# A change to a kernel

A Trainium2 kernel in raw Bass. Each change is traced through the code before it is run; then its result is given, and at the end why.

## The inputs

The reference program's inputs, by name, type and shape:

~~~text
L0_attn_x: float32 [2, 1024, 128]
L0_attn_Wq: float32 [128, 128]
L0_attn_Wk: float32 [128, 128]
L0_attn_Wv: float32 [128, 128]
L0_attn_Wf: float32 [128, 128]
L0_attn_bf: float32 [128]
L0_attn_Wg: float32 [128, 128]
L0_attn_Wout: float32 [128, 128]
L0_attn_gamma: float32 [128]
L0_attn_beta: float32 [128]
L0_ffn_W1: float32 [512, 128]
L0_ffn_b1: float32 [512]
L0_ffn_W2: float32 [128, 512]
L0_ffn_b2: float32 [128]
L1_attn_W_attn: float32 [128, 256]
L1_attn_b_attn: float32 [256]
L1_attn_W_k2: float32 [128, 128]
L1_attn_b_k2: float32 [128]
L1_attn_W_proj: float32 [128, 128]
L1_attn_b_proj: float32 [128]
L1_ffn_Wr: float32 [8, 128]
L1_ffn_br: float32 [8]
L1_ffn_W1: float32 [8, 512, 128]
L1_ffn_b1: float32 [8, 512]
L1_ffn_W2: float32 [8, 128, 512]
L1_ffn_b2: float32 [8, 128]
L2_attn_ln_gamma: float32 [128]
L2_attn_ln_beta: float32 [128]
L2_attn_Wq: float32 [128, 1024]
L2_attn_Wk: float32 [128, 1024]
L2_attn_Wv: float32 [128, 1024]
L2_attn_Wo: float32 [1024, 128]
L2_ffn_w_up: float32 [512, 128]
L2_ffn_w_down: float32 [128, 512]
L3_attn_lmlg: float32 [128]
L3_attn_theta: float32 [128]
L3_attn_last_conv_init: float32 [128]
L3_ffn_norm_g: float32 [128]
L3_ffn_norm_b: float32 [128]
L3_ffn_slot_g: float32 [128]
L3_ffn_slot_b: float32 [128]
L3_ffn_scale: float32 [1]
L3_ffn_slot_embeds: float32 [16, 64, 128]
L3_ffn_Wg: float32 [16, 128, 256]
L3_ffn_bg: float32 [16, 256]
L3_ffn_Wu: float32 [16, 128, 256]
L3_ffn_bu: float32 [16, 256]
L3_ffn_Wd: float32 [16, 256, 128]
L3_ffn_bd: float32 [16, 128]
~~~

## The kernel

This version passes the check below. Parts that the changes do not touch are left out, as marked.

~~~python
from contextlib import ExitStack
import numpy as np
import concourse.bass as bass
from concourse import mybir
F32 = mybir.dt.float32
F32R = mybir.dt.float32r
BF16 = mybir.dt.bfloat16
ALU = mybir.AluOpType
ACT = mybir.ActivationFunctionType
AX = mybir.AxisListType.X
P = 128
D = 128
BATCH, SEQ = 2, 1024
TOK = BATCH * SEQ
NT = TOK // P
TPB = SEQ // P
CH = 512
NCH = TOK // CH
TPC = CH // P
DFF = 4 * D
MFF = DFF // P
# ... lines 22 to 24 left out
ds = bass.ds
class Stage:
# ... lines 27 to 35 left out
    def sb(self, name, shape, dt=F32):
        return self.stack.enter_context(self.nc.sbuf_tensor(f"{self.name}_{name}", shape, dt))
    def ps(self, name, shape, dt=F32):
        return self.stack.enter_context(self.nc.psum_tensor(f"{self.name}_{name}", shape, dt))
    def sem(self, name):
        self.sems.append(self.nc.alloc_semaphore(name=f"{self.name}_{name}"))
        return self.sems[-1]
class Chain:
    def __init__(self, eng, sem, first=0):
        self.eng, self.sem, self.first, self.n = eng, sem, first, 0
# ... lines 46 to 62 left out
def wait(eng, sem, value):
    if not (isinstance(value, int) and value <= 0):
        eng.wait_ge(sem, at_turn(value))
# ... lines 66 to 70 left out
def normalise(nc, C, name, src, dst, dstT=None, again=None, gamma=None, beta=None, columns=None, tiles=NT):
    HALF = tiles // 2
    with Stage(nc, name) as S:
# ... lines 74 to 78 left out
        turned = S.ps("turned", [P, tiles // TPC, CH])
# ... lines 80 to 132 left out
                def _(pe):
                    for g in range(tiles // TPC):
                        pe.wait_ge(normed, g + 1)
                        for k in range(TPC):
                            mm = pe.transpose(turned[:, g, k * P:(k + 1) * P], dst[:, g * TPC + k, :], C.ident[:, :])
                        mm.then_inc(turned_ok, 1)
                @block.scalar
                def _(act):
                    for g in range(tiles // TPC):
                        act.wait_ge(turned_ok, g + 1)
                        at = slice(g * CH, (g + 1) * CH)
                        if columns is None:
                            act.copy(dstT[:, at], turned[:, g, :]).then_inc(stored, 1)
                        else:
                            act.activation(dstT[:, at], turned[:, g, :], ACT.Identity, bias=columns[:, 1:2],
                                           scale=columns[:, 0:1]).then_inc(stored, 1)
def begin(nc, C, I, E, blank, weights, pairs, X):
    NW = 2 * len(weights)
    with Stage(nc, "begin") as S:
        raw = S.sb("raw", [P, NW, DFF])
# ... lines 153 to 161 left out
        turned = S.ps("turned", [P, NW, DFF])
# ... lines 163 to 243 left out
            def _(act):
                for k, (W1, W2, floor, up, down) in enumerate(weights):
                    act.wait_ge(turned_ok, 2 * k + 1)
                    act.copy(up[:, :], turned[:, 2 * k, :])
            @block.tensor
            def _(pe):
                pe.wait_ge(made, 3)
                pe.wait_ge(summed, NW)
                pe.matmul(total[:, 0:NW], C.ones[:, :], rows[:, :], start=True, stop=True).then_inc(totalled, 1)
                for w in range(NW):
                    pe.wait_ge(signed_ok, w + 1)
                    for m in range(MFF):
                        mm = pe.transpose(turned[:, w, m * P:(m + 1) * P], sign[:, w, m * P:(m + 1) * P], C.ident[:, :])
                    mm.then_inc(turned_ok, 1)
def ffn(nc, C, name, X, xnT, up, down, b1, b2, fetch=None):
    with Stage(nc, name) as S:
        xT = [S.sb(f"xT_{part}", [P, TOK], F32R) for part in ("high", "low")]
        whole = S.sb("whole", [P, MFF, CH])
        hidden = [[S.sb(f"hidden{k}_{part}", [P, MFF, CH], F32R) for part in ("high", "low")] for k in range(2)]
        outT = [S.sb(f"outT{k}", [P, CH]) for k in range(2)]
        p_up = S.ps("p_up", [P, MFF, CH])
        p_down = S.ps("p_down", [P, CH])
        p_turn = S.ps("p_turn", [P, CH])
        up_ready = S.sem("up_ready")
# ... lines 268 to 271 left out
        with nc.Block() as block:
            if fetch is not None:
                @block.sync
                def _(sp):
                    fetch(sp)
            @block.tensor
            def _(pe):
# ... lines 279 to 286 left out
                def turn(c):
                    wait(pe, out_copied, c + 1)
                    wait(pe, added, c)
                    for t in range(TPC):
                        mm = pe.transpose(p_turn[:, t * P:(t + 1) * P], outT[c % 2][:, t * P:(t + 1) * P], C.ident[:, :])
                    mm.then_inc(turned_ok, 1)
# ... lines 293 to 325 left out
            def _(dve):
# ... lines 327 to 332 left out
                def split(c):
                    at = slice(c * CH, (c + 1) * CH)
                    wait(dve, x_high, c + 1)
                    dve.tensor_tensor(xT[1][:, at], xnT[:, at], xT[0][:, at].bitcast(F32), ALU.subtract).then_inc(x_split, 1)
                split(0)
                split(1)
                for c in range(NCH):
                    for m in range(MFF):
                        wait(dve, high_done, c * MFF + m + 1)
# ... lines 342 to 347 left out
                    dve.tensor_scalar(outT[c % 2][:, :], p_down[:, :], b2, None, ALU.add).then_inc(out_copied, 1)
# ... lines 349 to 351 left out
def ffn_rms(nc, C, name, X, xnT, up, down, fetch=None):
    G = NT // TPC
    with Stage(nc, name) as S:
        xT = [S.sb(f"xT_{part}", [P, TOK], F32R) for part in ("high", "low")]
        whole = [S.sb(f"whole{k}", [P, DFF]) for k in range(3)]
        square = [S.sb(f"square{k}", [P, DFF]) for k in range(2)]
        turned = [S.sb(f"turned{k}", [P, DFF]) for k in range(2)]
        sums, root, scale = S.sb("sums", [P, NT]), S.sb("root", [P, NT]), S.sb("scale", [P, NT])
        p_up = [S.ps(f"p_up{k}", [P, CH]) for k in range(2)]
        p_turn = [S.ps(f"p_turn{k}", [P, CH]) for k in range(2)]
        p_out = [S.ps(f"p_out{k}", [P, CH]) for k in range(2)]
        x_high, x_low = S.sem("x_high"), S.sem("x_low")
        up_ready, gelu_done, squared = S.sem("up_ready"), S.sem("gelu_done"), S.sem("squared")
        turn_ready, copied, down_done, added = S.sem("turn_ready"), S.sem("copied"), S.sem("down_done"), S.sem("added")
        own_pool, scale_ready = S.sem("own_pool"), S.sem("scale_ready")
        with nc.Block() as block:
            if fetch is not None:
                @block.sync
                def _(sp):
                    fetch(sp)
            @block.tensor
            def _(pe):
                def up_product(n):
# ... lines 375 to 378 left out
                    mm.then_inc(up_ready, 1)
                def turn(n):
                    wait(pe, gelu_done, n + 1)
                    wait(pe, copied, n - 1)
                    for m in range(MFF):
                        mm = pe.transpose(p_turn[n % 2][:, m * P:(m + 1) * P], whole[n % 3][:, m * P:(m + 1) * P], C.ident[:, :])
                    mm.then_inc(turn_ready, 1)
# ... lines 386 to 401 left out
            def _(act):
                def split(c):
                    at = slice(c * CH, (c + 1) * CH)
                    act.copy(xT[0][:, at], xnT[:, at]).then_inc(x_high, 1)
                def gelu(n):
                    wait(act, up_ready, n + 1)
                    wait(act, turn_ready, n - 2)
                    wait(act, squared, n - 2)
                    act.activation(whole[n % 3][:, :], p_up[n % 2][:, :], ACT.Gelu).then_inc(gelu_done, 1)
                def sum_squares(n):
                    wait(act, gelu_done, n + 1)
                    act.activation(square[n % 2][:, :], whole[n % 3][:, :], ACT.Square, accum_out=sums[:, n:n + 1]).then_inc(squared, 1)
# ... lines 414 to 423 left out
            def _(pool):
                chain = Chain(pool, own_pool)
                for g in range(G):
                    at = slice(g * TPC, (g + 1) * TPC)
                    wait(pool, squared, (g + 1) * TPC)
                    chain.step(pool.tensor_scalar(root[:, at], sums[:, at], 1.0 / DFF, None, ALU.mult))
                    chain.step(pool.tensor_tensor(root[:, at], root[:, at], C.half[:, 0:TPC], ALU.pow))
                    chain.step(pool.tensor_scalar(root[:, at], root[:, at], RMS_EPS, 2.0, ALU.add, ALU.mult))
                    pool.tensor_tensor(scale[:, at], root[:, at], C.neg_one[:, 0:TPC], ALU.pow).then_inc(scale_ready, 1)
            @block.vector
            def _(dve):
                def split(c):
                    at = slice(c * CH, (c + 1) * CH)
                    wait(dve, x_high, c + 1)
                    dve.tensor_tensor(xT[1][:, at], xnT[:, at], xT[0][:, at].bitcast(F32), ALU.subtract).then_inc(x_low, 1)
                def copy_turned(n):
                    wait(dve, turn_ready, n + 1)
                    wait(dve, down_done, n - 1)
                    dve.tensor_copy(turned[n % 2][:, :], p_turn[n % 2][:, :]).then_inc(copied, 1)
# ... lines 443 to 465 left out
def fetch_scan(sp, I, G):
    for n in G.W:
        sp.dma_start(G.W[n][:, :], I[f"L0_attn_{n}"]).then_inc(G.loaded, 16)
    sp.dma_start(G.bf[:, :], I["L0_attn_bf"].unsqueeze(1)).then_inc(G.loaded, 16)
    sp.dma_start(G.gamma[:, :], I["L0_attn_gamma"].partition_broadcast(P)).then_inc(G.loaded, 16)
    sp.dma_start(G.beta[:, :], I["L0_attn_beta"].partition_broadcast(P)).then_inc(G.loaded, 16)
# ... lines 472 to 480 left out
                def _(dve):
                    dve.wait_ge(G.loaded, 16 * 9)
                    for j in range(HD):
                        for rep, w in ((krep_w, W["Wk"]), (qrep_w, W["Wq"])):
                            dve.tensor_copy(rep[:, j, :].rearrange("p (h i) -> p h i", i=HD),
                                            w[:, j:D:HD].unsqueeze(2).to_broadcast([P, H, HD]))
# ... lines 487 to 489 left out
def scan_over_tokens(nc, C, S, W, bf, krep_w, qrep_w, xnT, mixed):
# ... lines 491 to 497 left out
    p_out = S.ps("p_out", [P, SEQ])
# ... lines 499 to 506 left out
    with nc.Block() as block:
# ... lines 508 to 544 left out
        def _(act):
            with act.Fori(0, BATCH) as b:
                act.wait_ge(vk_done, b * HD)
                act.wait_ge(v_ready, b + 1)
                act.copy(vT[:, :], p_k[0][:, :]).then_inc(v_stored, 1)
                act.wait_ge(f_ready, b + 1)
                act.activation(gT[:, :], p_q[:, :], ACT.Sigmoid, bias=bf[:, 0:1]).then_inc(g_stored, 1)
                act.wait_ge(summed, (b + 1) * HD)
                act.copy(mixed[:, ds(b * TPB, TPB), :], p_out[:, :].rearrange("p (t d) -> p t d", d=D)
                         ).then_inc(out_stored, 1)
# ... lines 555 to 572 left out
def gate_and_project(nc, C, X, xnT, mixed, Wg, Wout):
    G = NT // TPC
    with Stage(nc, "gate") as S:
# ... lines 576 to 579 left out
        p_turn = S.ps("p_turn", [P, 2, CH])
        p_proj = S.ps("p_proj", [P, 2, CH])
        gate_ready, gate_done = S.sem("gate_ready"), S.sem("gate_done")
        gated_done, turned, turned_stored = S.sem("gated_done"), S.sem("turned"), S.sem("turned_stored")
        projected, added = S.sem("projected"), S.sem("added")
        with nc.Block() as block:
            @block.tensor
            def _(pe):
# ... lines 588 to 596 left out
                for g in range(G):
# ... lines 598 to 604 left out
                    mm.then_inc(turned, 1)
# ... lines 606 to 614 left out
            def _(act):
                for g in range(G):
                    act.wait_ge(gate_ready, g + 1)
                    act.activation(gate[:, g * TPC:(g + 1) * TPC, :],
                                   p_gate[:, g % 2, :].rearrange("p (t d) -> p t d", d=D), ACT.Silu).then_inc(gate_done, 1)
                    act.wait_ge(turned, g + 1)
                    act.copy(gatedT[:, g * CH:(g + 1) * CH], p_turn[:, g % 2, :]).then_inc(turned_stored, 1)
            @block.vector
            def _(dve):
                for g in range(G):
                    t = slice(g * TPC, (g + 1) * TPC)
                    dve.wait_ge(gate_done, g + 1)
                    dve.tensor_tensor(gated[:, t, :], gate[:, t, :], mixed[:, t, :], ALU.mult).then_inc(gated_done, 1)
                    dve.wait_ge(projected, g + 1)
                    dve.tensor_tensor(X[:, t, :], X[:, t, :], p_proj[:, g % 2, :].rearrange("p (t d) -> p t d", d=D),
                                      ALU.add).then_inc(added, 1)
NEXP = 8
NSL = (TOK + NEXP * (P - 1)) // P
ROW = D + 1
class Experts:
# ... lines 635 to 641 stand in the diff
        self.rank = S.sb("rank", [P, NEXP])
        self.before = S.sb("before", [P, P])
        self.same = S.sb("same", [P, NEXP, NT])
        self.multiples = S.sb("multiples", [P, NT])
        self.tiles = S.sb("tiles", [P, NSL])
        self.rows = {n: nc.dram_tensor(f"moe_{n}_rows", [NSL * P, ROW], F32, kind="Internal") for n in "ab"}
        self.results = nc.dram_tensor("moe_results", [TOK + NSL * P, D], F32, kind="Internal")
        self.fetched, self.blanked = S.sem("fetched"), S.sem("blanked")
def fetch_experts(sp, I, E, raw1, raw2):
    for e in range(0, NEXP, 2):
        two = slice(e, e + 2)
# ... lines 653 to 693 stand in the diff
    LOADS = -(-NSL // GROUP)
    with Stage(nc, name) as S:
        sent_rows = S.sb("sent_rows", [P, NT, ROW])
        logits = S.sb("logits", [P, NT, NEXP])
        best = S.sb("best", [P, NT])
# ... lines 699 to 712 left out
        begun = S.sb("begun", [1, NSL, NEXP])
        owner = S.sb("owner", [1, NSL])
        owner_index = S.sb("owner_index", [1, NSL + 1], I32)
        x_rows = S.sb("x_rows", [P, NSL, ROW])
        xT = S.sb("xT", [P, NSL * P])
        whole = [S.sb(f"whole{k}", [P, DFF]) for k in range(2)]
        hidden = [S.sb(f"hidden{k}", [P, DFF]) for k in range(2)]
        result = [S.sb(f"result{k}", [P, D]) for k in range(4)]
# ... lines 721 to 737 stand in the diff
            def _(sp):
                sp.wait_ge(scattered, 16 * NT)
                for g in range(LOADS):
                    js = slice(g * GROUP, min((g + 1) * GROUP, NSL))
                    sp.dma_start(x_rows[:, js, :], rows[js.start * P:js.stop * P, :].rearrange("(j p) w -> p j w", p=P)
# ... lines 743 to 756 stand in the diff
                    pool.indirect_dma_start(rows[:, :], bass.IndirectOffsetOnAxis(ap=slot_index[:, t:t + 1], axis=0),
                                            sent_rows[:, t, :], None).then_inc(scattered, 16)
                for j in range(NSL):
                    pool.wait_ge(result_done, j + 1)
                    pool.indirect_dma_start(results[:, :], bass.IndirectOffsetOnAxis(
                        ap=x_rows[:, j, D:ROW].bitcast(U32), axis=0), result[j % 4][:, :], None).then_inc(returned[j % 4], 16)
            @block.tensor
            def _(pe):
                def turn_x(g):
                    pe.wait_ge(x_loaded[g], 16)
                    wait(pe, x_stored, g - 1)
                    for j in range(g * GROUP, min((g + 1) * GROUP, NSL)):
                        mm = pe.transpose(p_x[g % 2][:, j % GROUP * P:(j % GROUP + 1) * P], x_rows[:, j, 0:D], C.ident[:, :])
                    mm.then_inc(x_turned, 1)
# ... lines 771 to 790 stand in the diff
                for t in range(NT):
                    mm = pe.matmul(p_x[0][:, t * NEXP:(t + 1) * NEXP], xnT[:, t * P:(t + 1) * P], E.WrT[:, :],
                                   start=True, stop=True)
                mm.then_inc(logits_ready, 1)
                pe.wait_ge(summed, 1)
                pe.matmul(p_up[1][:, 0:NEXP], C.ones[:, :], upto[:, :, NT - 1], start=True, stop=True).then_inc(totals, 1)
                pe.wait_ge(summed, 2)
# ... lines 798 to 803 stand in the diff
                up(0)
                turn_x(1)
# ... lines 806 to 812 stand in the diff
                        down(j - 1)
                down(NSL - 1)
            @block.scalar
            def _(act):
                def store_x(g):
                    act.wait_ge(x_turned, g + 1)
                    js = slice(g * GROUP * P, min((g + 1) * GROUP, NSL) * P)
                    act.copy(xT[:, js], p_x[g % 2][:, 0:js.stop - js.start]).then_inc(x_stored, 1)
# ... lines 821 to 832 stand in the diff
            def _(dve):
                chain = Chain(dve, own)
                dve.wait_ge(logits_ready, 1)
                chain.step(dve.tensor_tensor(logits[:, :, :], p_x[0][:, 0:NT * NEXP].rearrange("p (t e) -> p t e", e=NEXP),
                                             per_feature(E.br[:, :], NT), ALU.add))
# ... lines 838 to 848 left out
                chain.step(dve.tensor_copy(count[:, :], p_up[1][:, 0:NEXP]))
                chain.step(dve.tensor_tensor(more[:, :, :], count[:, :].unsqueeze(2).to_broadcast([P, NEXP, NT]),
                                             E.multiples[:, :].unsqueeze(1).to_broadcast([P, NEXP, NT]), ALU.is_gt))
# ... lines 852 to 856 left out
                chain.step(dve.tensor_tensor(place[:, :, :], p_up[0][:, 0:P].rearrange("p (e t) -> p e t", e=NEXP),
                                             offset[:, :].unsqueeze(2).to_broadcast([P, NEXP, NT]), ALU.add))
                chain.step(dve.tensor_tensor(place[:, :, :], place[:, :, :], pick[:, :, :], ALU.mult))
                chain.step(dve.tensor_reduce(slot[:, :], place[:, :, :].rearrange("p e t -> p t e"), AX, ALU.add))
                dve.tensor_copy(slot_index[:, :], slot[:, :]).then_inc(slotted, 1)
                chain.step(dve.tensor_tensor(begun[:, :, :], E.tiles[0:1, :].unsqueeze(2).to_broadcast([1, NSL, NEXP]),
                                             begins[0:1, :].unsqueeze(1).to_broadcast([1, NSL, NEXP]), ALU.is_ge))
# ... lines 864 to 879 stand in the diff
                    if j + 1 < NSL:
                        add_bias(j + 1)
# ... lines 882 to 890 stand in the diff
NP = 3
VW = HD + 1
PAIRS = ((0, 0), (0, 1), (0, 2), (1, 0), (1, 1), (2, 0))
KR = len(PAIRS) * HD
# ... lines 895 to 899 left out
class QuadSets:
    def __init__(self, M, parts):
        self.parts = parts
        self.q = M.sb("qs", [P, SETS, 2, SEQ], BF16)
        self.k = M.sb("ks", [P, SETS, 2, SEQ], BF16)
# ... lines 905 to 934 left out
def project_and_split(nc, C, I, xn, xnT, parts, V, both, sets, out_bias, shifted, masks, halves, ident16):
    PAIR = float(np.array([0x3F803F80], np.uint32).view(np.float32)[0])
    SCALE = float(HD) ** -0.5
    with Stage(nc, "mix1_proj") as S:
# ... lines 939 to 953 left out
        with nc.Block() as block:
            @block.sync
            def _(sp):
                sp.dma_start(W[:, 0:2, :].rearrange("p a d -> p (a d)"), I["L1_attn_W_attn"]).then_inc(loaded, 16)
                sp.dma_start(W[:, 2, :], I["L1_attn_W_k2"]).then_inc(loaded, 16)
                sp.dma_start(bias[:, 0:2], I["L1_attn_b_attn"].rearrange("(a p) -> p a", p=P),
                             allow_slow_non_contiguous=True).then_inc(loaded, 16)
                sp.dma_start(bias[:, 2:3], I["L1_attn_b_k2"].unsqueeze(1)).then_inc(loaded, 16)
                sp.dma_start(out_bias[:, :], I["L1_attn_b_proj"].partition_broadcast(P)).then_inc(loaded, 16)
                sp.dma_start(shifted[0:112, :, :], xn[1:113, :, :]).then_inc(shifted_ok, 16)
                sp.dma_start(shifted[112:127, :, :], xn[113:128, :, :]).then_inc(shifted_ok, 16)
                sp.dma_start(shifted[127:128, 0:NT - 1, :], xn[0:1, 1:NT, :]).then_inc(shifted_ok, 16)
                sp.dma_start(shifted[127:128, NT - 1, :], xn[0:1, 0, :]).then_inc(shifted_ok, 16)
                for n, name in enumerate(("q", "k", "k2")):
                    sp.wait_ge(split, NCH * (n + 1))
                    for a in range(NP):
                        for b in range(BATCH):
                            sp.dma_start(parts[name][a, :, b * H:(b + 1) * H, :].rearrange("d h s -> h d s"),
                                         split_part(a, n, slice(b * SEQ, (b + 1) * SEQ))).then_inc(sent[n], 16)
                    if name == "k":
                        sp.wait_ge(ones_set, 2)
                        for k in range(2):
                            sp.wait_ge(sent[k], 16 * NP * BATCH)
                        fetch_quad(sp, sets, 0)
                fetch_quad(sp, sets, 1)
                sp.wait_ge(sent[2], 16 * NP * BATCH)
                sp.wait_ge(shifted_ok, 64)
            @block.tensor
            def _(pe):
                pe.wait_ge(loaded, 80)
                for n in range(3):
                    for c in range(NCH):
                        i = n * NCH + c
                        if i >= 2:
                            pe.wait_ge(stored, i - 1)
                        pe.matmul(p[:, i % 2, :], W[:, n, :], xnT[:, c * CH:(c + 1) * CH],
                                  start=True, stop=True).then_inc(ready, 1)
            @block.scalar
            def _(act):
                act.wait_ge(biased, 1)
                for i in range(N):
# ... lines 995 to 998 left out
                    if i == 2 * NCH:
                        act.wait_ge(sent[0], 16 * NP * BATCH)
# ... lines 1001 to 1062 left out
def causal_attention(nc, C, X, sets, out_bias, V, Y, shifted, masks, halves, ident16):
# ... lines 1064 to 1074 left out
    with Stage(nc, "mix1_a") as S:
# ... lines 1076 to 1093 left out
        with nc.Block() as block:
# ... lines 1095 to 1234 left out
            def _(dve):
# ... lines 1236 to 1249 left out
                def split_max(m):
                    whole = part_max[:, :, :, 0:TPB]
# ... lines 1252 to 1291 left out
def project_out(nc, C, I, X, Y):
    G = NT // TPC
    with Stage(nc, "mix1_out") as S:
        W = S.sb("W", [P, D])
        totalT = S.sb("totalT", [P, TOK])
        p_turn = S.ps("p_turn", [P, 2, CH])
        p_out = S.ps("p_out", [P, 2, CH])
        loaded, cleared, summed = S.sem("loaded"), S.sem("cleared"), S.sem("summed")
        turned, stored, ready, added = S.sem("turned"), S.sem("stored"), S.sem("ready"), S.sem("added")
        with nc.Block() as block:
            @block.sync
            def _(sp):
                sp.dma_start(W[:, :], I["L1_attn_W_proj"]).then_inc(loaded, 16)
            @block.gpsimd
            def _(pool):
                for b in range(BATCH):
                    pool.memset(Y[1][0:1, b * TPB, :], 0.0).then_inc(cleared, 1)
            @block.vector
            def _(dve):
                dve.wait_ge(cleared, BATCH)
                for g in range(G):
                    t = slice(g * TPC, (g + 1) * TPC)
                    dve.tensor_tensor(Y[0][:, t, :], Y[0][:, t, :], Y[1][:, t, :], ALU.add).then_inc(summed, 1)
                for g in range(G):
                    t = slice(g * TPC, (g + 1) * TPC)
                    dve.wait_ge(ready, g + 1)
                    dve.tensor_tensor(X[:, t, :], X[:, t, :], p_out[:, g % 2, :].rearrange("p (t d) -> p t d", d=D),
                                      ALU.add).then_inc(added, 1)
            @block.tensor
            def _(pe):
                def turn(g):
                    pe.wait_ge(summed, g + 1)
                    if g >= 2:
                        pe.wait_ge(stored, g - 1)
                    for k in range(TPC):
                        mm = pe.transpose(p_turn[:, g % 2, k * P:(k + 1) * P], Y[0][:, g * TPC + k, :], C.ident[:, :])
                    mm.then_inc(turned, 1)
# ... lines 1329 to 1342 left out
            def _(act):
                for g in range(G):
                    act.wait_ge(turned, g + 1)
                    act.copy(totalT[:, g * CH:(g + 1) * CH], p_turn[:, g % 2, :]).then_inc(stored, 1)
# ... lines 1347 to 1372 left out
def alibi_heads(nc, C, I, G, xnT, X):
# ... lines 1374 to 1376 left out
    with Stage(nc, "mix2_h") as S:
# ... lines 1378 to 1387 left out
        turned = [S.sb(f"turned{c}", [P, TPB, CH]) for c in range(2)]
# ... lines 1389 to 1405 left out
        with nc.Block() as block:
            @block.sync
            def _(sp):
                for u in range(3, HEADS):
                    wait(sp, o_added, (u - 3) * 2)
                    fetch_head(sp, I, G, u)
# ... lines 1412 to 1432 left out
            def _(pe):
# ... lines 1434 to 1471 left out
                def turn(u, t):
# ... lines 1473 to 1685 left out
            def _(act):
                chain = Chain(act, own_act)
                chain.step(act.activation(gamma[:, :], lmlg, ACT.Exp))
                act.activation(gamma[:, :], gamma[:, :], ACT.Exp, scale=-1.0).then_inc(decayed, 1)
                act.wait_ge(reduced, 1)
                act.activation(re_c[:, :], angle[:, :], ACT.Sin).then_inc(cos_done, 1)
# ... lines 1692 to 1720 left out
            def _(pool):
                chain = Chain(pool, own_pool)
                pool.wait_ge(past_done, 1)
                chain.step(pool.tensor_tensor(y0[:, :, :], x0, per_feature(past0[:, :], TPB), ALU.add))
                chain.step(pool.tensor_tensor(y0[:, :, :], y0[:, :, :], x0, ALU.mult))
                pool.tensor_tensor(X[:, 0:TPB, :], X[:, 0:TPB, :], y0[:, :, :], ALU.add)
# ... lines 1727 to 1731 left out
MSF = SFF // P
# ... lines 1733 to 1735 left out
        self.raw = S.sb("raw", [P, ST, D])
# ... lines 1737 to 1742 left out
        self.fetched = S.sem("fetched")
# ... lines 1744 to 1757 left out
def slot_directions(nc, C, E, se_parts):
    with Stage(nc, "slots") as S:
# ... lines 1760 to 1763 left out
        with nc.Block() as block:
            @block.vector
            def _(dve):
                dve.tensor_scalar(gamma[:, :], C.row["L3_ffn_slot_g"], C.scale[:, 0:1], None, ALU.mult)
                dve.tensor_scalar(beta[:, :], C.row["L3_ffn_slot_b"], C.scale[:, 0:1], None, ALU.mult)
                dve.wait_ge(E.fetched, 16 * SLOT_FETCHES)
            @block.tensor
            def _(pe):
                pe.wait_ge(E.fetched, 16 * SLOT_FETCHES)
                pe.transpose(p_b[:, 0:2 * SE * MSF], E.b_rows[:, :], C.ident[0:2 * SE * MSF, 0:2 * SE * MSF]
                             ).then_inc(b_turned, 1)
            @block.scalar
            def _(act):
                act.wait_ge(b_turned, 1)
                act.copy(E.b_cols[:, :], p_b[:, 0:2 * SE * MSF])
        normalise(nc, C, "slots_norm", E.raw, E.raw, seT, gamma=gamma[:, :], beta=beta[:, :], tiles=ST)
        with nc.Block() as block:
            @block.scalar
            def _(act):
                act.copy(se_parts[0][:, :], seT[:, :]).then_inc(high_done, 1)
            @block.vector
            def _(dve):
                dve.wait_ge(high_done, 1)
                dve.tensor_tensor(se_parts[1][:, :], seT[:, :], se_parts[0][:, :].bitcast(F32), ALU.subtract)
# ... lines 1788 to 1795 left out
def softmax_apply(nc, C, name, into, X, xn, xnT, x_parts, se_parts, slotsT, eout):
# ... lines 1797 to 1807 left out
    with Stage(nc, name) as S:
# ... lines 1809 to 1811 left out
        turned = [S.sb(f"turned{k}", [P, SEQ]) for k in range(2)]
# ... lines 1813 to 1821 left out
        with nc.Block() as block:
            @block.tensor
            def _(pe):
# ... lines 1825 to 1837 left out
                def turn(i):
                    wait(pe, exp_done, i + 1)
                    for h in range(2):
                        wait(pe, t_second if h else t_first, i)
                        for j in range(TPC):
                            at = (h * TPC + j) * P
                            mm = pe.transpose(p_t[h][:, j * P:(j + 1) * P], e[i % 2][:, at:at + P], C.ident[:, :])
                        mm.then_inc(t_ready, 1)
# ... lines 1846 to 1879 left out
            def _(act):
                def split(c):
                    at = slice(c * CH, (c + 1) * CH)
                    act.copy(x_parts[0][:, at], xnT[:, at]).then_inc(x_high, 1)
# ... lines 1884 to 1889 left out
                def store_turned(i):
                    wait(act, t_ready, 2 * i + 1)
                    wait(act, w_ready, i - 1)
                    act.copy(turned[i % 2][:, 0:CH], p_t[0][:, :]).then_inc(t_first, 1)
# ... lines 1894 to 1912 left out
            def _(dve):
# ... lines 1914 to 1923 left out
                def store_turned(i):
                    wait(dve, t_ready, 2 * i + 2)
                    wait(dve, w_ready, i - 1)
                    dve.tensor_copy(turned[i % 2][:, CH:SEQ], p_t[1][:, :]).then_inc(t_second, 1)
# ... lines 1928 to 1958 left out
def slot_experts(nc, C, E, name, slotsT, eout):
    K = 4
    with Stage(nc, name) as S:
        gate = [S.sb(f"gate{k}", [P, MSF, P]) for k in range(K)]
        hidden = [S.sb(f"hidden{k}", [P, MSF, P]) for k in range(K)]
        p_up = [S.ps(f"p_up{k}", [P, 2, MSF, P]) for k in range(K)]
        p_out = [S.ps(f"p_out{k}", [P, CH]) for k in range(2)]
        up_ready, gate_done, hidden_done = S.sem("up_ready"), S.sem("gate_done"), S.sem("hidden_done")
# ... lines 1967 to 1970 left out
        with nc.Block() as block:
            @block.tensor
            def _(pe):
                def up(e):
                    wait(pe, hidden_done, e - K + 1)
# ... lines 1976 to 1979 left out
                    mm.then_inc(up_ready, 1)
                def down(t):
                    wait(pe, hidden_done, 2 * t + 2)
# ... lines 1983 to 2000 left out
            def _(act):
                for e in range(SE):
                    wait(act, up_ready, e + 1)
                    wait(act, hidden_done, e - K + 1)
                    for m in range(MSF):
                        ins = act.activation(gate[e % K][:, m, :], p_up[e % K][:, 0, m, :], ACT.Gelu, bias=bias(0, e, m))
                    ins.then_inc(gate_done, 1)
            @block.vector
            def _(dve):
                def finish(t):
                    wait(dve, down_done, t + 1)
                    dve.tensor_tensor(eout[:, :, t, :], p_out[t % 2][:, 0:BATCH * D].rearrange("p (b d) -> p b d", d=D),
                                      E.bd[:, t, :].unsqueeze(1).to_broadcast([P, BATCH, D]), ALU.add).then_inc(stored, 1)
                for e in range(SE):
# ... lines 2015 to 2019 left out
                    ins.then_inc(hidden_done, 1)
# ... lines 2021 to 2023 left out
def build_program(nc, I, out):
    with ExitStack() as stack:
        class C:
            pass
        def sb(name, shape, dt=F32):
            return stack.enter_context(nc.sbuf_tensor(name, shape, dt))
        C.ident = sb("ident", [P, P])
        C.ones = sb("ones", [P, P])
        C.zeros = sb("zeros", [P, P])
        C.half = sb("half", [P, NT])
        C.neg_half = sb("neg_half", [P, NT])
        C.rms_eps = sb("rms_eps", [P, NT])
        C.neg_one = sb("neg_one", [P, NT])
        X = sb("X", [P, NT, D])
        xn = sb("xn", [P, NT, D])
        xnT = sb("xnT", [P, TOK])
        ROWS = ("L3_ffn_norm_g", "L3_ffn_norm_b", "L3_ffn_slot_g",
                "L3_ffn_slot_b", "L3_attn_lmlg", "L3_attn_theta", "L3_attn_last_conv_init")
        C.rows = sb("rows", [P, len(ROWS), D])
        C.row = {r: C.rows[:, n, :] for n, r in enumerate(ROWS)}
        b1, b2 = sb("ffn0_b1", [P, MFF]), sb("ffn0_b2", [D, 1])
        C.scale = sb("scale", [P, 1])
        C.columns = sb("columns", [P, 2])
        C.dist = sb("dist", [P, DIST0 + SEQ])
# ... lines 2048 to 2051 left out
        def layer_norm(name, **kw):
            normalise(nc, C, name, X, xn, xnT, **kw)
        up2, down2 = sb("ffn2_up", [P, DFF], F32R), sb("ffn2_down", [P, MFF, D], F32R)
        with Stage(nc, "moe") as M:
            E = Experts(nc, M)
            with Stage(nc, "ffn0") as S:
                up, down = S.sb("up", [P, DFF], F32R), S.sb("down", [P, MFF, D], F32R)
                blank = S.sb("blank", [P, NSL, ROW])
                raw1, raw2 = S.sb("raw1", [P, NEXP, MFF, D]), S.sb("raw2", [P, NEXP, DFF])
# ... lines 2061 to 2063 left out
                layer_norm("ln0a")
                def fetch_ahead(sp):
                    fetch_scan(sp, I, G)
                    fetch_experts(sp, I, E, raw1, raw2)
                ffn(nc, C, "ffn0a", X, xnT, up, down, b1, b2[:, 0:1], fetch=fetch_ahead)
                layer_norm("ln0b")
# ... lines 2070 to 2078 stand in the diff
            moe_ffn(nc, C, E, "moe_b", X, xn, xnT)
        with Stage(nc, "ffn2") as S:
            layer_norm("ln2a", again="rms")
            G = HeadWeights(nc, S)
            ffn_rms(nc, C, "ffn2a", X, xnT, up2, down2, fetch=lambda sp: fetch_first_heads(sp, I, G))
            layer_norm("ln2b", again="layer", columns=C.columns)
            alibi_attention_mixer(nc, C, I, G, X, xn, xnT)
            with Stage(nc, "ffn3") as T:
                E = SlotExperts(nc, T)
                layer_norm("ln2c", again="rms")
# ... lines 2089 to 2091 left out
                layer_norm("ln3a", again="layer", gamma=C.row["L3_ffn_norm_g"], beta=C.row["L3_ffn_norm_b"])
                soft_moe_ffn(nc, C, E, "ffn3a", X, xn, xnT, se_parts)
# ... lines 2094 to 2098 left out
def store_outputs(nc, X, out):
    with Stage(nc, "store_x") as S:
        stored = S.sem("stored")
        with nc.Block() as block:
            @block.sync
            def _(sp):
                for b in range(BATCH):
                    sp.dma_start(out[b].rearrange("(t p) d -> p t d", p=P),
                                 X[:, b * TPB:(b + 1) * TPB, :]).then_inc(stored, 16)
                sp.wait_ge(stored, 16 * BATCH)
# ... lines 2109 to 2131 left out
~~~

## The check

Each version is built for the chip and then run in the instruction-level simulator with its race detector on. The run must end, and the outputs must be finite and agree with the reference within bounds. A version can fail by a data race, a semaphore race, a deadlock, NaN or inf, wrong values, a read of memory that it has not written, or a refusal by the build. The simulator fills memory that was never written with NaN and refuses most reads of bytes that still belong to an earlier tile. The race detector takes semaphore waits and drains, with what follows from them, as order. Queue order serves between TensorE's matmuls and transposes, except in the row-tile case below; on another engine it does not order a compute instruction's write after an earlier compute instruction's read, whatever the distance. It also counts as data races, when nothing orders them, two engines on one PSUM bank and 32-partition quadrant, reads included; two matmuls from different row tiles of one tiling mode into one bank and quadrant; and two Pool instructions in which different Q7 cores both read or both write the same 16 partitions, the cores being counted from each operand's start partition. A wait on an engine's compute instruction covers its earlier compute instructions. Most reads of SBUF or PSUM bytes last written under another tensor's name are refused, padding included.

## Change 1, to the kernel above

~~~diff
--- before.py
+++ after.py
@@ -635,7 +635,7 @@
     def __init__(self, nc, S):
         self.W1T = S.sb("W1T", [P, NEXP, DFF])
         self.W2T = S.sb("W2T", [P, NEXP, MFF, D])
-        self.b1 = S.sb("b1", [P, NEXP * DFF])
+        self.b1 = S.sb("b1", [P, NEXP * MFF])
         self.b2 = S.sb("b2", [P, NEXP * D])
         self.WrT = S.sb("WrT", [P, NEXP])
         self.br = S.sb("br", [P, NEXP])
@@ -653,41 +653,12 @@
         sp.dma_start(raw1[:, two, :, :].rearrange("p e m d -> p (e m) d"),
                      I["L1_ffn_W1"][two].rearrange("e (m p) d -> p (e m) d", p=P)).then_inc(E.fetched, 16)
         sp.dma_start(raw2[:, two, :], I["L1_ffn_W2"][two].rearrange("e d f -> d e f")).then_inc(E.fetched, 16)
-    sp.dma_start(E.b1[:, :], I["L1_ffn_b1"].rearrange("e f -> (e f)").partition_broadcast(P)).then_inc(E.fetched, 16)
+    sp.dma_start(E.b1[:, :], I["L1_ffn_b1"].rearrange("e (m p) -> p (e m)", p=P), allow_slow_non_contiguous=True
+                 ).then_inc(E.fetched, 16)
     sp.dma_start(E.b2[:, :], I["L1_ffn_b2"].rearrange("e d -> (e d)").partition_broadcast(P)).then_inc(E.fetched, 16)
     sp.dma_start(E.WrT[:, :], I["L1_ffn_Wr"].rearrange("e d -> d e"), allow_slow_non_contiguous=True).then_inc(E.fetched, 16)
     sp.dma_start(E.br[:, :], I["L1_ffn_br"].partition_broadcast(P)).then_inc(E.fetched, 16)
-def turn_experts(nc, C, E, raw1, raw2):
-    with Stage(nc, "moe_turn") as S:
-        p = [S.ps(f"p{k}", [P, 2, DFF]) for k in range(2)]
-        turned, first_stored, second_stored = S.sem("turned"), S.sem("first_stored"), S.sem("second_stored")
-        with nc.Block() as block:
-            @block.sync
-            def _(sp):
-                sp.wait_ge(E.blanked, 32)
-            @block.tensor
-            def _(pe):
-                pe.wait_ge(E.fetched, 16 * (NEXP + 4))
-                for e in range(NEXP):
-                    wait(pe, first_stored, e - 1)
-                    wait(pe, second_stored, e - 1)
-                    for w in range(2):
-                        for m in range(MFF):
-                            raw = raw1[:, e, m, :] if w == 0 else raw2[:, e, m * P:(m + 1) * P]
-                            mm = pe.transpose(p[e % 2][:, w, m * P:(m + 1) * P], raw, C.ident[:, :])
-                    mm.then_inc(turned, 1)
-            @block.scalar
-            def _(act):
-                for e in range(NEXP):
-                    act.wait_ge(turned, e + 1)
-                    act.copy(E.W1T[:, e, :], p[e % 2][:, 0, :]).then_inc(first_stored, 1)
-            @block.vector
-            def _(dve):
-                for e in range(NEXP):
-                    dve.wait_ge(turned, e + 1)
-                    dve.tensor_copy(E.W2T[:, e, :, :].rearrange("p m d -> p (m d)"), p[e % 2][:, 1, :]
-                                    ).then_inc(second_stored, 1)
-def moe_ffn(nc, C, E, name, X, xn, xnT):
+def moe_ffn(nc, C, E, name, X, xn, xnT, raw=None):
     U32, I32 = mybir.dt.uint32, mybir.dt.int32
     rows, results = E.rows[name[-1]], E.results
     GROUP = 4
@@ -721,17 +692,19 @@
         y = S.sb("y", [P, NT, D])
         p_x = [S.ps(f"p_x{k}", [P, CH]) for k in range(2)]
         p_up = [S.ps(f"p_up{k}", [P, CH]) for k in range(2)]
-        p_turn = [S.ps(f"p_turn{k}", [P, CH]) for k in range(2)]
-        p_out = [S.ps(f"p_out{k}", [P, CH]) for k in range(2)]
+        p_weights = S.ps("p_weights", [P, 2, DFF])
+        p_out = S.ps("p_out", [P, 2, CH])
+        w1, w1_ready = [S.sb(f"w1_{k}", [P, DFF]) for k in range(2)], S.sem("w1_ready")
+        weights_turned, first_stored, second_stored = S.sem("weights_turned"), S.sem("first_stored"), S.sem("second_stored")
         numbered, logits_ready, own, picked, summed = (S.sem("numbered"), S.sem("logits_ready"), S.sem("own"),
                                                        S.sem("picked"), S.sem("summed"))
         totals, ranks, copied, slotted, owned = (S.sem("totals"), S.sem("ranks"), S.sem("copied"), S.sem("slotted"),
                                                  S.sem("owned"))
         scattered, x_loaded, x_turned, x_stored = (S.sem("scattered"), [S.sem(f"x_loaded{k}") for k in range(LOADS)],
                                                    S.sem("x_turned"), S.sem("x_stored"))
-        up_ready, whole_done, turned, hidden_done = (S.sem("up_ready"), S.sem("whole_done"), S.sem("turned"),
-                                                     S.sem("hidden_done"))
-        out_ready, result_done, y_loaded = S.sem("out_ready"), S.sem("result_done"), S.sem("y_loaded")
+        up_ready, whole_done, hidden_done = S.sem("up_ready"), S.sem("whole_done"), S.sem("hidden_done")
+        out_ready, result_done = S.sem("out_ready"), S.sem("result_done")
+        y_loaded = [S.sem(f"y_loaded{g}") for g in range(NT // TPC)]
         returned = [S.sem(f"returned{k}") for k in range(4)]
         with nc.Block() as block:
             @block.sync
@@ -743,14 +716,15 @@
                                  ).then_inc(x_loaded[g], 16)
                 for k in range(4):
                     sp.wait_ge(returned[k], 16 * len(range(k, NSL, 4)))
-                for b in range(BATCH):
-                    sp.dma_start(y[:, b * TPB:(b + 1) * TPB, :],
-                                 results[b * SEQ:(b + 1) * SEQ, :].rearrange("(t p) d -> p t d", p=P)).then_inc(y_loaded, 16)
+                for g in range(NT // TPC):
+                    sp.dma_start(y[:, g * TPC:(g + 1) * TPC, :],
+                                 results[g * CH:(g + 1) * CH, :].rearrange("(t p) d -> p t d", p=P)).then_inc(y_loaded[g], 16)
             @block.gpsimd
             def _(pool):
                 pool.iota(sent_rows[:, :, D].bitcast(I32), pattern=[[P, NT]], base=0, channel_multiplier=1
                           ).then_inc(numbered, 1)
                 pool.wait_ge(numbered, 1)
+                pool.wait_ge(E.blanked, 32)
                 pool.wait_ge(copied, NT // TPC)
                 pool.wait_ge(slotted, 1)
                 for t in range(NT):
@@ -771,20 +745,25 @@
                 def up(j):
                     wait(pe, x_stored, j // GROUP + 1)
                     wait(pe, whole_done, j - 1)
-                    pe.matmul(p_up[j % 2][:, :], xT[:, j * P:(j + 1) * P],
-                              E.W1T[:, ds(owners[j], 1), :].rearrange("p e f -> p (e f)"), start=True, stop=True
-                              ).then_inc(up_ready, 1)
-                def turn(j):
-                    wait(pe, whole_done, j + 1)
-                    wait(pe, hidden_done, j - 1)
+                    wait(pe, w1_ready, j + 1)
                     for m in range(MFF):
-                        mm = pe.transpose(p_turn[j % 2][:, m * P:(m + 1) * P], whole[j % 2][:, m * P:(m + 1) * P], C.ident[:, :])
-                    mm.then_inc(turned, 1)
+                        mm = pe.matmul(p_up[j % 2][:, m * P:(m + 1) * P], w1[j % 2][:, m * P:(m + 1) * P],
+                                       xT[:, j * P:(j + 1) * P], start=True, stop=True)
+                    mm.then_inc(up_ready, 1)
+                def turn_weights(e):
+                    p = p_out if e % 2 else p_weights
+                    wait(pe, first_stored, e - 1)
+                    wait(pe, second_stored, e - 1)
+                    for w in range(2):
+                        for m in range(MFF):
+                            block_of = raw[0][:, e, m, :] if w == 0 else raw[1][:, e, m * P:(m + 1) * P]
+                            mm = pe.transpose(p[:, w, m * P:(m + 1) * P], block_of, C.ident[:, :])
+                    mm.then_inc(weights_turned, 1)
                 def down(j):
                     wait(pe, hidden_done, j + 1)
                     wait(pe, result_done, j - 1)
                     for m in range(MFF):
-                        mm = pe.matmul(p_out[j % 2][:, 0:D], hidden[j % 2][:, m * P:(m + 1) * P],
+                        mm = pe.matmul(p_out[:, j % 2, 0:D], hidden[j % 2][:, m * P:(m + 1) * P],
                                        E.W2T[:, ds(owners[j], 1), m, :].rearrange("p e d -> p (e d)"),
                                        start=(m == 0), stop=(m == MFF - 1))
                     mm.then_inc(out_ready, 1)
@@ -798,6 +777,12 @@
                 pe.matmul(p_up[0][:, 0:P], E.before[:, :], pick[:, :, :].rearrange("p e t -> p (e t)"), start=True, stop=False)
                 pe.matmul(p_up[0][:, 0:P], C.ones[:, :], earlier[:, :, :].rearrange("p e t -> p (e t)"), start=False, stop=True
                           ).then_inc(ranks, 1)
+                if raw is not None:
+                    pe.wait_ge(E.fetched, 16 * (NEXP + 4))
+                    for e in range(NEXP):
+                        turn_weights(e)
+                    wait(pe, first_stored, NEXP)
+                    wait(pe, second_stored, NEXP)
                 pe.wait_ge(owned, 1)
                 owners = [pe.value_load(owner_index[0:1, j:j + 1], min_val=0, max_val=NEXP - 1) for j in range(NSL)]
                 turn_x(0)
@@ -806,7 +791,6 @@
                 for j in range(NSL):
                     if j + 1 < NSL:
                         up(j + 1)
-                    turn(j)
                     if j % GROUP == 1 and j // GROUP + 2 < LOADS:
                         turn_x(j // GROUP + 2)
                     if j:
@@ -821,12 +805,26 @@
                 for g in range(NT // TPC):
                     t = slice(g * TPC, (g + 1) * TPC)
                     act.copy(sent_rows[:, t, 0:D], xn[:, t, :]).then_inc(copied, 1)
+                if raw is not None:
+                    for e in range(NEXP):
+                        act.wait_ge(weights_turned, e + 1)
+                        act.copy(E.W1T[:, e, :], (p_out if e % 2 else p_weights)[:, 0, :]).then_inc(first_stored, 1)
+                act.wait_ge(owned, 1)
+                owners = [act.value_load(owner_index[0:1, j:j + 1], min_val=0, max_val=NEXP - 1) for j in range(NSL)]
+                def bring_w1(j):
+                    wait(act, first_stored, NEXP if raw is not None else 0)
+                    wait(act, up_ready, j - 1)
+                    act.copy(w1[j % 2][:, :], E.W1T[:, ds(owners[j], 1), :].rearrange("p e f -> p (e f)")).then_inc(w1_ready, 1)
+                bring_w1(0)
+                bring_w1(1)
                 store_x(0)
                 store_x(1)
                 for j in range(NSL):
-                    act.wait_ge(turned, j + 1)
+                    act.wait_ge(whole_done, j + 1)
                     wait(act, out_ready, j - 1)
-                    act.activation(hidden[j % 2][:, :], p_turn[j % 2][:, :], ACT.Relu).then_inc(hidden_done, 1)
+                    act.activation(hidden[j % 2][:, :], whole[j % 2][:, :], ACT.Relu).then_inc(hidden_done, 1)
+                    if j + 2 < NSL:
+                        bring_w1(j + 2)
                     if j % GROUP == 1 and j // GROUP + 2 < LOADS:
                         store_x(j // GROUP + 2)
             @block.vector
@@ -864,16 +862,23 @@
                 chain.step(dve.tensor_reduce(owner[:, :], begun[:, :, :], AX, ALU.add))
                 dve.tensor_scalar(owner_index[:, 0:NSL], owner[:, :], -1.0, None, ALU.add).then_inc(owned, 1)
                 dve.wait_ge(owned, 1)
+                if raw is not None:
+                    for e in range(NEXP):
+                        dve.wait_ge(weights_turned, e + 1)
+                        dve.tensor_copy(E.W2T[:, e, :, :].rearrange("p m d -> p (m d)"), (p_out if e % 2 else p_weights)[:, 1, :]
+                                        ).then_inc(second_stored, 1)
                 owners = [dve.value_load(owner_index[0:1, j:j + 1], min_val=0, max_val=NEXP - 1) for j in range(NSL)]
                 def add_bias(j):
                     dve.wait_ge(up_ready, j + 1)
-                    wait(dve, turned, j - 1)
-                    dve.tensor_tensor(whole[j % 2][:, :], p_up[j % 2][:, :], E.b1[:, ds(owners[j] * DFF, DFF)], ALU.add
+                    wait(dve, hidden_done, j - 1)
+                    dve.tensor_tensor(whole[j % 2][:, :].rearrange("p (m t) -> p m t", t=P),
+                                      p_up[j % 2][:, :].rearrange("p (m t) -> p m t", t=P),
+                                      E.b1[:, ds(owners[j] * MFF, MFF)].unsqueeze(2).to_broadcast([P, MFF, P]), ALU.add
                                       ).then_inc(whole_done, 1)
                 def finish(j):
                     dve.wait_ge(out_ready, j + 1)
                     wait(dve, returned[j % 4], 16 * (j // 4))
-                    dve.tensor_tensor(result[j % 4][:, :], p_out[j % 2][:, 0:D], E.b2[:, ds(owners[j] * D, D)], ALU.add
+                    dve.tensor_tensor(result[j % 4][:, :], p_out[:, j % 2, 0:D], E.b2[:, ds(owners[j] * D, D)], ALU.add
                                       ).then_inc(result_done, 1)
                 add_bias(0)
                 for j in range(NSL):
@@ -882,9 +887,9 @@
                     if j:
                         finish(j - 1)
                 finish(NSL - 1)
-                dve.wait_ge(y_loaded, 16 * BATCH)
-                for b in range(BATCH):
-                    t = slice(b * TPB, (b + 1) * TPB)
+                for g in range(NT // TPC):
+                    t = slice(g * TPC, (g + 1) * TPC)
+                    dve.wait_ge(y_loaded[g], 16)
                     dve.scalar_tensor_tensor(out=X[:, t, :], in0=y[:, t, :], scalar=0.5, in1=X[:, t, :],
                                              op0=ALU.mult, op1=ALU.add)
 UNITS = BATCH * H
@@ -2070,9 +2075,8 @@
                 gated_scan_mixer(nc, C, G, X, xn, xnT)
                 layer_norm("ln0c")
                 ffn(nc, C, "ffn0b", X, xnT, up, down, b1, b2[:, 0:1])
-                turn_experts(nc, C, E, raw1, raw2)
-            layer_norm("ln1a")
-            moe_ffn(nc, C, E, "moe_a", X, xn, xnT)
+                layer_norm("ln1a")
+                moe_ffn(nc, C, E, "moe_a", X, xn, xnT, raw=(raw1, raw2))
             layer_norm("ln1b")
             stacked_attention_mixer(nc, C, I, X, xn, xnT)
             layer_norm("ln1c")
~~~

### Trace

1. Hunks in order.
 - `E.b1` shrinks from `[P, NEXP * DFF]` (16 KiB per partition) to `[P, NEXP * MFF]` (128 B).
 - `fetch_experts` loads b1 as columns, `"e (m p) -> p (e m)"`. `turn_experts` is removed, and `moe_ffn` gains `raw`.
 - PSUM: `p_turn` goes, and `p_weights` and `p_out`, each `[P, 2, 512]`, come in. `w1_0`, `w1_1` and new semaphores are added. `y_loaded` is split into four.
 - Pool: `pool.wait_ge(E.blanked, 32)` moves in.
 - PE: `up` gives a transposed product from `w1`, `turn` is gone, and `turn_weights` is added after the ranks.
 - ACT: W1T copies, `value_load`, `bring_w1`, and Relu from `whole`.
 - DVE: W2T copies, `add_bias` with broadcast columns, `p_out` reindexed, four final adds.
 - Caller: `ln1a` and `moe_a` move inside stage `ffn0`, with `raw=(raw1, raw2)`.

2. PSUM space. A bank is 512 fp32 per partition. `p_x` takes 2, `p_up` 2, `p_weights` 2 and `p_out` 2, which is 8 of 8. It fits exactly.

3. SBUF space. `moe_a` now coexists with `raw1`, `raw2` (16 KiB each) and `blank` (23·129·4 = 11868 B). The same stage already held `ffn0a`: `xT` 16, `whole` 8, four `hidden` 32 and `outT` 4 KiB make 60 KiB, with the old 16 KiB b1 as well. The printed large tiles of `moe_a` are `sent_rows` 8256 B, `x_rows` 11868 B, `xT` 11776 B, `whole` 4, `hidden` 4, `result` 2, `y` 8 and `w1` 4 KiB, about 54 KiB, plus small routing tiles. Against 76 KiB freed from that earlier peak, space is no concern.

4. Do the values still match? W1T comes from `raw1[:, e, m, :]`, with f on partitions and d along the row, so its transpose is [d, f]. `pe.matmul(p_up..., w1[..m..], xT[..j..])` computes lhsT.T @ rhs, giving [f of block m, token] in columns m·128 to m·128+127. `E.b1[p, e*4+m]` is b1[e][m·128+p], broadcast over 128 tokens. After Relu, `hidden[:, m*P:(m+1)*P]` is [f, token], the lhsT that `down` needs, and W2T from raw2 [d, f] is [f, d]. Four `start=True` products in one bank clear bits only, by the Trainium skill's PSUM page; none of them accumulates onto another, so data survive. Layout agrees.

5. Weight-turn ring. At e=0 and e=1 the waits are -1 and 0, both skipped. At e=2, `first_stored >= 1` and `second_stored >= 1` mean expert 0 was read out of `p_weights`. At e=7 the waits are 6, so expert 5 has left `p_out`. ACT reads half 0 and DVE half 1, which are separate banks. PE writes the other pair meanwhile. Before the experts, PE waits for both counts to reach 8, so `down(0)` cannot overwrite a live `p_out`. Sound.

6. Could the new order deadlock? DVE sets `owned` before its W2T loop, and needs only `totals` and `ranks`, which PE issues before turning weights. ACT's W1T loop comes after `copied`. Then `bring_w1(0)` and `bring_w1(1)` need `first_stored` 8, skipped waits on `up_ready`, and `owned`. At j=0 PE `up(1)` needs `w1_ready` 2, already given. ACT at j=0 waits `whole_done` 1, stores `hidden`, then `bring_w1(2)` needs `up_ready` 1. At j=10 PE runs `up(11)`, needing `w1_ready` 12, produced in ACT's iteration 9; that iteration needs `out_ready` 8, from `down(7)` in PE iteration 8. At j=22 no `up` or `bring_w1` follows, and `down(21)` then `down(22)` close it. No cycle.

7. Buffer reuse. `w1[j % 2]` is rewritten after `up_ready >= j-1`, that is after `up(j-2)`. `whole[j % 2]` is rewritten after `hidden_done >= j-1`, after Relu j-2. `hidden` waits `out_ready >= j-1`, and `p_up` waits `whole_done >= j-1`. Each matches a ring of two.

8. The removed block carried two waits: `sp.wait_ge(E.blanked, 32)` and `pe.wait_ge(E.fetched, 16 * (NEXP + 4))`. The first reappears on Pool before the scatter into `rows`, so blanking precedes it. The count of the second is 16·12: 8 for the pair loads and 4 for b1, b2, WrT, br. It too reappears, but inside `if raw is not None`, after `.then_inc(ranks, 1)`.

9. Which fetched bytes are read before that wait? `fetch_experts` loads `raw1`, `raw2`, `E.b1`, `E.b2`, `E.WrT` and `E.br`. The first two are read by `turn_weights`, after it. `E.b1` and `E.b2` are read by DVE after its `weights_turned` waits, which follow PE's wait. `E.WrT` differs: PE's body, after its function definitions, begins with `for t in range(NT): mm = pe.matmul(p_x[0]..., xnT[...], E.WrT[:, :], ...)`. The definitions end at `mm.then_inc(out_ready, 1)` and the loop follows with no wait between. `E.br` is read by DVE's first step after `dve.wait_ge(logits_ready, 1)`, and `logits_ready` comes from those very products.

10. Does something earlier order the `E.WrT` load? It is issued by SP in `ffn0a` through `fetch_ahead` and increments only `E.fetched`. `gated_scan`'s `dve.wait_ge(G.loaded, 16 * 9)` covers other DMAs on another semaphore; the Trainium skill's DMA page says completion is not FIFO per issuing engine and that only the full semaphore count shows the data landed. `ffn0b` and `ln1a` take no `E` argument. Lines left out around them could matter by naming `E.fetched`, but no printed caller passes it. A block end may drain engines, but the DMA runs on the SDMA engines; the printed code puts explicit waits such as `sp.wait_ge(E.blanked, 32)` at the end of a block for this purpose. Nothing printed orders the load's write before the read.

11. Would the values betray it as NaN first? The load is issued long before `moe_a`, with a whole mixer and another `ffn` between, so data would normally have landed. The missing order is what remains, on every schedule.

12. Remaining places. ACT's `value_load` follows `owned`. `y_loaded[g]` counts 16 per own semaphore, waited singly. `moe_b` skips the weights, and its reads follow `moe_a`'s PE wait. All close.

13. Forecast: the first fault should be the unordered write of `E.WrT` by DMA against PE's read in the logits product, with `E.br` beside it on DVE. It is a data race independent of timing; the other rings hold.

Verdict before the run: it fails with a data race (chance of passing: 7 in 100).

### Result

The version failed with a data race.

~~~text
RaceCondition: Single-core race (core 0)
READ(moe_WrT) without proper synchronization with prior op WRITE(moe_WrT) that updates moe_fetched to 176, but this READ only waited on moe_fetched >= 0. The prior op is SDMA packets on HWDGE queue of SP (qSPDynamicHW) engines 0,1,2,3,4,5,6,7,8,9,10,11,12,13,14,15 (#39 on engine 0).
Prior Instruction I-390 :  SP DMACopy out=[dt.float32@moe_WrT_set:[[8, 128], [1, 8], [1, 1]]] in=[dt.float32@in_L1_ffn_Wr_dram_set:[[1, 128], [128, 8], [1, 1]]] queue=qSPDynamicHW mode=Copy oob_is_err=True cce_op=AluOpType.bypass single_packet=False ant_dge_precooked=True  update:S[moe_fetched]+=16
Current Instruction I-2111 :  PE Matmult out=[dt.float32@moe_a_p_x0_set:[[512, 128], [1, 8]]] in=[dt.float32@moe_WrT_set:[[8, 128], [1, 8]], dt.float32@xnT_set:[[2048, 128], [1, 128]]] start_tensor_calc=True stop_tensor_calc=True tile_size=(128, 128) tile_position=(0, 0) 
~~~

## Trying a fix

Steps 9 and 10 found this fault: I-2111 is the logits product, I-390 the `E.WrT` load, which is the eleventh increment, 176. The wait for 192 inside `if raw is not None` comes too late; it has to precede the first product, where it also orders `E.br` for DVE through `logits_ready`.

~~~diff
--- before.py
+++ after.py
@@ -768,4 +768,5 @@
                                        start=(m == 0), stop=(m == MFF - 1))
                     mm.then_inc(out_ready, 1)
+                pe.wait_ge(E.fetched, 16 * (NEXP + 4))
                 for t in range(NT):
                     mm = pe.matmul(p_x[0][:, t * NEXP:(t + 1) * NEXP], xnT[:, t * P:(t + 1) * P], E.WrT[:, :],
@@ -779,5 +780,4 @@
                           ).then_inc(ranks, 1)
                 if raw is not None:
-                    pe.wait_ge(E.fetched, 16 * (NEXP + 4))
                     for e in range(NEXP):
                         turn_weights(e)
~~~

PE now waits for all twelve loads, 192, before it reads `E.WrT`; the raw weights stay covered by queue order, and DVE's `E.br`, `E.b1` and `E.b2` reads follow PE's signals. The loads depend on nothing in `moe_a`, so no cycle arises, and in `moe_b` the count already stands. The remaining risk is a second fault in the later rings or dynamic copies, which the first one hid; their counts hold on paper. Chance of passing: 86 in 100.

The patched version passed the check.

The pass confirms the repaired order and shows nothing hidden behind the first fault; the patched version was not run on a chip. Moving the wait cures the fault and keeps all of change 1. It orders a little more than the fault asks: the logits and rank products now wait for the raw weights and biases too, because twelve loads share `E.fetched`. No run tested any other hunk alone.

## Why change 1 failed

The deciding rule is in the Trainium skill's DMA page: only the full semaphore count shows that the data landed. Before change 1, `turn_experts` made PE wait for the full count and ran ahead of `moe_a`, which protected both `E.WrT` and `E.br`.

On a chip nothing orders the load either, but it is issued before the scan mixer and `ffn0b`, so stale weights are possible yet unlikely; not run.

The trace in hindsight. Steps 8 and 9 decided it, by the true cause.

Step 8 is false in "The removed block carried two waits": `turn_experts` holds six wait lines, `E.blanked`, `E.fetched`, `first_stored`, `second_stored` and `turned` twice. The two named are those on semaphores from outside it. Step 6 is false in "needs only `totals` and `ranks`": DVE also waits on `logits_ready`, as step 9 says, but PE issues that earlier still, so its conclusion stands. Step 3's sizes add to 54428 B, about 53 KiB and not 54, which changes nothing.

Step 10 rested on left-out lines and on a guess about block ends; the message, with a wait of only 0 on `moe_fetched`, settles both. The unordered read of `E.br`, which no message named, is covered in the patched version too. Its pass also bears out, for the simulator, what the trace said of space, rings and deadlock.

To carry over. When a removed stage held the only wait on a batch of DMA loads, list every tensor in that batch, the small ones such as a router's weights included, and check that its first reader still comes after a wait that covers its load.
